# A change to a kernel

A Trainium2 kernel in Tile for eight cores. Each change is traced through the code before it is run; then its result is given, and at the end why.

## The inputs

From the reference program:

~~~python
kernel_name = 'mk_prb_d1_jaxref_r4_f7141c'
~~~

The reference program's inputs, by name, type and shape, before any split over the cores:

~~~text
L0_attn_input_tensor: bfloat16 [8, 512, 256]
L0_attn_ln_gamma: bfloat16 [256]
L0_attn_ln_beta: bfloat16 [256]
L0_attn_W_in: bfloat16 [256, 1160]
L0_attn_b_in: bfloat16 [1160]
L0_attn_A_log: bfloat16 [8]
L0_attn_D_skip: bfloat16 [8]
L0_attn_dt_bias: bfloat16 [8]
L0_attn_W_out: bfloat16 [512, 256]
L0_attn_b_out: bfloat16 [256]
L0_ffn_Wq: bfloat16 [256, 256]
L0_ffn_bq: bfloat16 [256]
L0_ffn_Wk: bfloat16 [256, 256]
L0_ffn_bk: bfloat16 [256]
L0_ffn_Wv: bfloat16 [256, 256]
L0_ffn_bv: bfloat16 [256]
L0_ffn_Wo: bfloat16 [256, 256]
L0_ffn_bo: bfloat16 [256]
L0_ffn_router_w: bfloat16 [256, 1]
L0_ffn_router_b: bfloat16 [1]
L0_ffn_W1: bfloat16 [4, 256, 1024]
L0_ffn_b1: bfloat16 [4, 1024]
L0_ffn_W2: bfloat16 [4, 1024, 256]
L0_ffn_b2: bfloat16 [4, 256]
L0_ffn_ln1_g: bfloat16 [256]
L0_ffn_ln1_b: bfloat16 [256]
L0_ffn_ln2_g: bfloat16 [256]
L0_ffn_ln2_b: bfloat16 [256]
~~~

## The kernel

This version passes the check below.

~~~python
from concourse import bass, mybir
from concourse.bass import MemoryType
BF = mybir.dt.bfloat16
F32 = mybir.dt.float32
F16 = mybir.dt.float16
I32 = mybir.dt.int32
ACT = mybir.ActivationFunctionType
OP = mybir.AluOpType
AX = mybir.AxisListType
EPS = 1e-5
def input_shard_spec():
    return {"L0_attn_input_tensor": (("core_a", "core_b", "hbm"), None, None)}
def bc(ap, dim, n):
    s = list(ap.shape)
    return ap.unsqueeze(dim).broadcast_to(s[:dim] + [n] + s[dim:])
def kernel(tc, ins, outs):
    nc = tc.nc
    V, S, T, G = nc.vector, nc.scalar, nc.tensor, nc.gpsimd
    A = {k[8:]: v for k, v in ins.items() if k.startswith("L0_attn_")}
    F = {k[7:]: v for k, v in ins.items() if k.startswith("L0_ffn_")}
    x_in = A["input_tensor"]
    import contextlib
    es = contextlib.ExitStack()
    with es:
        cst = es.enter_context(tc.tile_pool(name="cst", bufs=1))
        sm = es.enter_context(tc.tile_pool(name="sm", bufs=2))
        es_a = contextlib.ExitStack()
        pha = es_a.enter_context(tc.tile_pool(name="pha", bufs=1))
        wk = es_a.enter_context(tc.tile_pool(name="wk", bufs=2))
        def ct(shape, dt, name):
            return cst.tile(shape, dt, name=name, tag=name)
        def at(shape, dt, name):
            return pha.tile(shape, dt, name=name, tag=name)
        x_sb = ct([128, 4, 256], BF, "x_sb")
        def load_w(name, src, eng, kd, n):
            t = (at if name in ("win", "wq", "wkk", "wv", "wout") else ct)([128, kd, n], BF, name)
            eng.dma_start(out=t[:], in_=src.rearrange("(k p) n -> p k n", p=128))
            return t
        vr = ct([16, 128], BF, "vr")
        def row(r, src, n):
            nc.sync.dma_start(out=vr[r:r + n, :], in_=src.rearrange("(r c) -> r c", c=128))
        def bcast(name, src, n):
            t = ct([128, n], BF, name)
            nc.sync.dma_start(out=t[:], in_=bc(src, 0, 128))
            return t
        for tb in range(4):
            (nc.sync if tb % 2 == 0 else nc.scalar).dma_start(out=x_sb[:, tb, :], in_=x_in[0, tb * 128:(tb + 1) * 128, :])
        wq = load_w("wq", F["Wq"][:, :], nc.scalar, 2, 256)
        wkk = load_w("wkk", F["Wk"][:, :], nc.scalar, 2, 256)
        row(0, A["ln_gamma"][:], 2)
        row(2, A["ln_beta"][:], 2)
        row(6, F["bq"][:], 2)
        row(8, F["bk"][:], 2)
        row(10, F["bv"][:], 2)
        win = at([128, 2, 1160], BF, "win")
        nc.sync.dma_start(out=win[:, :, 1024:1160], in_=A["W_in"][:, 1024:1160].rearrange("(k p) n -> p k n", p=128))
        row(4, A["b_in"][1024:1152], 1)
        nc.sync.dma_start(out=vr[5:6, 0:64], in_=A["b_in"][1088:1152].unsqueeze(0))
        nc.sync.dma_start(out=vr[5:6, 64:128], in_=A["b_in"][1024:1088].unsqueeze(0))
        dtb_b = bcast("dtb_b", A["dt_bias"][:], 8)
        binc_b = bcast("binc_b", A["b_in"][1024:1160], 136)
        alog_b = bcast("alog_b", A["A_log"][:], 8)
        vr2 = ct([32, 128], BF, "vr2")
        wv = load_w("wv", F["Wv"][:, :], nc.sync, 2, 256)
        nc.sync.dma_start(out=win[:, :, 512:1024], in_=A["W_in"][:, 512:1024].rearrange("(k p) n -> p k n", p=128))
        dsk_b = bcast("dsk_b", A["D_skip"][:], 8)
        bin_b = bcast("bin_b", A["b_in"][512:1024], 512)
        brow = ct([128, 1024], BF, "brow")
        V.memset(brow[:], 0.0)
        nc.sync.dma_start(out=brow[0:1, 0:512], in_=A["b_in"][0:512].unsqueeze(0))
        nc.sync.dma_start(out=win[:, :, 0:512], in_=A["W_in"][:, 0:512].rearrange("(k p) n -> p k n", p=128))
        wo = load_w("wo", F["Wo"][:, :], nc.sync, 2, 256)
        wout = load_w("wout", A["W_out"][:, :], nc.sync, 4, 256)
        nc.sync.dma_start(out=brow[0:1, 512:768], in_=F["bo"][:].unsqueeze(0))
        nc.sync.dma_start(out=brow[0:1, 768:1024], in_=A["b_out"][:].unsqueeze(0))
        nc.sync.dma_start(out=brow[1:2, 768:1024], in_=F["ln2_b"][:].unsqueeze(0))
        g1_b = bcast("g1_b", F["ln1_g"][:], 256)
        b1l_b = bcast("b1l_b", F["ln1_b"][:], 256)
        g2_b = bcast("g2_b", F["ln2_g"][:], 256)
        rw_b = bcast("rw_b", F["router_w"].rearrange("a b -> (a b)"), 256)
        nc.sync.dma_start(out=vr2[:], in_=F["b1"].rearrange("e (r c) -> (e r) c", c=128))
        rb_b = bcast("rb_b", F["router_b"][:], 1)
        b2r = ct([128, 1024], BF, "b2r")
        V.memset(b2r[:], 0.0)
        nc.sync.dma_start(out=b2r[0:1, :], in_=F["b2"].rearrange("e n -> (e n)").unsqueeze(0))
        w1 = ct([128, 4, 2, 1024], BF, "w1")
        w2 = ct([128, 4, 8, 256], BF, "w2")
        for e in range(4):
            nc.sync.dma_start(out=w1[:, e], in_=F["W1"][e].rearrange("(k p) n -> p k n", p=128))
            nc.sync.dma_start(out=w2[:, e], in_=F["W2"][e].rearrange("(k p) n -> p k n", p=128))
        S.preload_act_table_set("natural_log_exp_and_others")
        one_bf = ct([128, 128], BF, "one_bf")
        V.memset(one_bf[:], 1.0)
        warm = ct([128, 512], BF, "warm")
        V.memset(warm[:], 1.0)
        one_h = ct([128, 128], F16, "one_h")
        V.memset(one_h[:], 1.0)
        ident = ct([128, 128], BF, "ident")
        G.affine_select(out=ident[:], in_=one_bf[:], pattern=[[-1, 128]], compare_op=OP.is_equal, fill=0.0, base=0, channel_multiplier=1)
        row0 = ct([128, 128], BF, "row0")
        G.affine_select(out=row0[:], in_=one_bf[:], pattern=[[0, 128]], compare_op=OP.is_ge, fill=0.0, base=0, channel_multiplier=-1)
        row1 = ct([128, 128], BF, "row1")
        G.affine_select(out=row1[:], in_=one_bf[:], pattern=[[0, 128]], compare_op=OP.is_ge, fill=0.0, base=1, channel_multiplier=-1)
        tri_bf = ct([128, 128], BF, "tri_bf")
        G.affine_select(out=tri_bf[:], in_=one_bf[:], pattern=[[1, 128]], compare_op=OP.is_ge, fill=0.0, base=0, channel_multiplier=-1)
        tri_h = ct([128, 128], F16, "tri_h")
        G.affine_select(out=tri_h[:], in_=one_h[:], pattern=[[1, 128]], compare_op=OP.is_ge, fill=0.0, base=0, channel_multiplier=-1)
        u_h = ct([128, 128], F16, "u_h")
        G.affine_select(out=u_h[:], in_=one_h[:], pattern=[[-1, 128]], compare_op=OP.is_gt, fill=0.0, base=0, channel_multiplier=1)
        hm = ct([128, 8], F32, "hm")
        V.memset(hm[:], 1.0)
        G.affine_select(out=hm[:], in_=hm[:], pattern=[[-16, 8]], compare_op=OP.is_ge, fill=0.0, base=0, channel_multiplier=1)
        G.affine_select(out=hm[:], in_=hm[:], pattern=[[16, 8]], compare_op=OP.is_ge, fill=0.0, base=15, channel_multiplier=-1)
        nhalf = ct([128, 8], F32, "nhalf")
        V.memset(nhalf[:], -0.5)
        def ln_stats(src, name, n):
            st = ct([128, n, 6], F32, name + "st")
            mv = ct([128, n, 2], F32, name + "mv")
            for i in range(n):
                V.bn_stats(out=st[:, i, :], in_=src(i))
            for i in range(n):
                V.bn_aggr(out=mv[:, i, :], in_=st[:, i, :])
            return mv
        psA = es_a.enter_context(tc.tile_pool(name="psA", bufs=3, space=MemoryType.PSUM))
        psS = es_a.enter_context(tc.tile_pool(name="psS", bufs=2, space=MemoryType.PSUM))
        psO = es_a.enter_context(tc.tile_pool(name="psO", bufs=1, space=MemoryType.PSUM))
        def pA(dt=F32, n=512):
            return psA.tile([128, n], dt, name="pA", tag="pA")
        wm = psS.tile([128, 4, 256], F32, name="sc", tag="sc")
        for i in range(14):
            T.matmul(wm[:, 0:2, :], lhsT=one_bf[:], rhs=warm[:], start=True, stop=True)
        mv = ln_stats(lambda i: x_sb[:, i, :], "x", 4)
        rs = ct([128, 8], F32, "rs")
        ve = ct([128, 8], F32, "ve")
        V.tensor_scalar(out=ve[:, 0:4], in0=mv[:, :, 1], scalar1=EPS, scalar2=None, op0=OP.add)
        V.scalar_tensor_tensor(out=ve[:, 4:8], in0=ve[:, 0:4], scalar=EPS, in1=mv[:, :, 1], op0=OP.mult, op1=OP.add)
        S.activation(out=ve[:], in_=ve[:], func=ACT.Ln)
        S.activation(out=rs[:], in_=ve[:], func=ACT.Exp, scale=-0.5)
        xn = ct([128, 4, 256], F32, "xn")
        xnb = at([128, 4, 256], BF, "xnb")
        nmb = at([128, 4, 256], BF, "nmb")
        for i in range(4):
            V.tensor_scalar(out=xnb[:, i, :], in0=x_sb[:, i, :], scalar1=mv[:, i, 0:1], scalar2=rs[:, i:i + 1], op0=OP.subtract, op1=OP.mult)
        xT = at([128, 2, 512], BF, "xT")
        uT = at([128, 2, 512], BF, "uT")
        for kd in range(2):
            pt = pA(BF, 1024)
            for tb in range(4):
                T.transpose(pt[:, tb * 128:(tb + 1) * 128], xnb[:, tb, kd * 128:(kd + 1) * 128], ident[:])
            S.copy(out=xT[:, kd, :], in_=pt[:, 0:512])
        vc = ct([128, 16], F32, "vc")
        pt = pA(BF, 1024)
        T.transpose(pt[:, 0:12], vr[0:12, :], ident[0:12, 0:12])
        V.tensor_copy(out=vc[:, 0:12], in_=pt[:, 0:12])
        b1c = ct([128, 32], F32, "b1c")
        def do_b1c():
            pt = pA(BF, 1024)
            T.transpose(pt[:, 0:32], vr2[:], ident[0:32, 0:32])
            V.tensor_copy(out=b1c[:], in_=pt[:, 0:32])
        bq4 = ct([128, 2], F32, "bq4")
        V.tensor_scalar(out=bq4[:], in0=vc[:, 6:8], scalar1=0.25, scalar2=None, op0=OP.mult)
        qT = at([128, 2, 512], BF, "qT")
        kT = at([128, 2, 512], BF, "kT")
        kz = at([128, 16, 512], BF, "kz")
        vaug = at([128, 4, 16, 17], BF, "vaug")
        G.memset(vaug[:], 1.0)
        def proj_fm(w, m):
            p = pA()
            for kd in range(2):
                T.matmul(p[:], lhsT=w[:, kd, m * 128:(m + 1) * 128], rhs=xT[:, kd, :], start=(kd == 0), stop=(kd == 1))
            return p
        def do_kz(h):
            V.tensor_scalar(out=kz[:, h, :], in0=kT[:, h // 8, :], scalar1=hm[:, h % 8:h % 8 + 1], scalar2=None, op0=OP.mult)
        def do_q(m):
            p = proj_fm(wq, m)
            S.activation(out=qT[:, m, :], in_=p[:], func=ACT.Identity, bias=bq4[:, m:m + 1], scale=0.25)
        def do_k(m):
            p = proj_fm(wkk, m)
            V.tensor_scalar(out=kT[:, m, :], in0=p[:], scalar1=vc[:, 8 + m:9 + m], scalar2=None, op0=OP.add)
        def do_v(kb):
            p = pA()
            for kd in range(2):
                T.matmul(p[:, 0:256], lhsT=xT[:, kd, kb * 128:(kb + 1) * 128], rhs=wv[:, kd, :], start=(kd == 0), stop=(kd == 1))
            S.copy(out=vaug[:, kb, :, 0:16], in_=p[:, 0:256].rearrange("p (h d) -> p h d", d=16))
        do_q(0)
        do_k(0)
        wmb = psO.tile([128, 2, 8, 17], F32, name="o", tag="o")
        wmf = wmb[:].rearrange("p a b c -> p (a b c)")
        for i in range(16):
            T.matmul(wmf[:, 0:256], lhsT=one_bf[:], rhs=warm[:, 0:256], start=True, stop=True)
        for h in range(3):
            do_kz(h)
        for i in range(4):
            V.tensor_scalar(out=nmb[:, i, :], in0=x_sb[:, i, :], scalar1=mv[:, i, 0:1], scalar2=rs[:, 4 + i:5 + i], op0=OP.subtract, op1=OP.mult)
        for kb in range(4):
            do_v(kb)
        for kd in range(2):
            pt = pA(BF, 1024)
            for tb in range(4):
                T.transpose(pt[:, tb * 128:(tb + 1) * 128], nmb[:, tb, kd * 128:(kd + 1) * 128], ident[:])
            S.activation(out=uT[:, kd, :], in_=pt[:, 0:512], func=ACT.Identity, scale=vc[:, kd:kd + 1], bias=vc[:, 2 + kd:3 + kd])
        btm = at([128, 4, 128], BF, "btm")
        G.memset(btm[:], 0.0)
        dtp = ct([128, 4, 8], F32, "dtp")
        dbias = ct([128, 8], F32, "dbias")
        V.tensor_tensor(out=dbias[:], in0=binc_b[:, 128:136], in1=dtb_b[:], op=OP.add)
        for tb in range(4):
            p = pA()
            for kd in range(2):
                T.matmul(p[:, 0:136], lhsT=uT[:, kd, tb * 128:(tb + 1) * 128], rhs=win[:, kd, 1024:1160], start=(kd == 0), stop=(kd == 1))
            V.tensor_tensor(out=dtp[:, tb, :], in0=p[:, 128:136], in1=dbias[:], op=OP.add)
            V.tensor_tensor(out=btm[:, tb, 0:64], in0=p[:, 0:64], in1=binc_b[:, 0:64], op=OP.add)
        aneg = ct([128, 8], F32, "aneg")
        S.activation(out=aneg[:], in_=alog_b[:], func=ACT.Exp)
        dab = ct([128, 32], F32, "dab")
        dtv = ct([128, 4, 8], F32, "dtv")
        dtf = dtp[:].rearrange("p a b -> p (a b)")
        V.scalar_tensor_tensor(out=dab[:], in0=dtf, scalar=-1.0, in1=dtf, op0=OP.mult, op1=OP.min)
        S.activation(out=dab[:], in_=dab[:], func=ACT.Exp)
        S.activation(out=dab[:], in_=dab[:], func=ACT.Ln, bias=1.0)
        V.scalar_tensor_tensor(out=dtv[:].rearrange("p a b -> p (a b)"), in0=dtf, scalar=0.0, in1=dab[:], op0=OP.max, op1=OP.add)
        dta = ct([128, 4, 8], F16, "dta")
        dtt = ct([128, 4, 8], F32, "dtt")
        V.tensor_tensor(out=dtt[:], in0=dtv[:], in1=bc(aneg[:], 1, 4), op=OP.mult)
        V.tensor_scalar(out=dta[:], in0=dtt[:], scalar1=-1.0, scalar2=-60000.0, op0=OP.mult, op1=OP.max)
        pd = pA()
        dflat = dta[:].rearrange("p a b -> p (a b)")
        T.matmul(pd[:, 0:32], lhsT=tri_h[:], rhs=dflat, start=True, stop=True)
        T.matmul(pd[:, 32:64], lhsT=u_h[:], rhs=dflat, start=True, stop=True)
        T.matmul(pd[:, 64:96], lhsT=one_h[:], rhs=dflat, start=True, stop=True)
        dec = ct([128, 3, 4, 8], F32, "dec")
        S.activation(out=dec[:].rearrange("p a b c -> p (a b c)"), in_=pd[:, 0:96], func=ACT.Exp)
        attn = ct([128, 4, 256], BF, "attn")
        aT = ct([128, 2, 512], BF, "aT")
        x1 = ct([128, 4, 256], F32, "x1")
        x1T = ct([128, 2, 512], BF, "x1T")
        keys = ct([128, 4], F32, "keys")
        msk = ct([128, 4, 4], F32, "msk")
        l1 = ct([128, 4, 2], F32, "l1")
        rs1 = ct([128, 4], F32, "rs1")
        def ln1_a(tb, ps):
            pt = ps(BF, 1024)
            for kd in range(2):
                T.transpose(pt[:, kd * 128:(kd + 1) * 128], attn[:, tb, kd * 128:(kd + 1) * 128], ident[:])
            for kd in range(2):
                V.tensor_scalar(out=aT[:, kd, tb * 128:(tb + 1) * 128], in0=pt[:, kd * 128:(kd + 1) * 128], scalar1=vc[:, 10 + kd:11 + kd], scalar2=None, op0=OP.add)
            p = ps()
            T.matmul(p[:, 0:256], lhsT=row0[:], rhs=brow[:, 512:768], start=True, stop=False)
            for kd in range(2):
                T.matmul(p[:, 0:256], lhsT=aT[:, kd, tb * 128:(tb + 1) * 128], rhs=wo[:, kd, :], start=False, stop=(kd == 1))
            V.tensor_tensor(out=x1[:, tb, :], in0=p[:, 0:256], in1=xn[:, tb, :], op=OP.add)
            st = sm.tile([128, 6], F32, name="st", tag="st")
            V.bn_stats(out=st[:], in_=x1[:, tb, :])
            V.bn_aggr(out=l1[:, tb, :], in_=st[:])
        def rstd(dst, mvs, n):
            v2 = sm.tile([128, 4], F32, name="v2", tag="v2")
            V.tensor_scalar(out=v2[:, 0:n], in0=mvs, scalar1=EPS, scalar2=None, op0=OP.add)
            G.tensor_tensor(out=dst, in0=v2[:, 0:n], in1=nhalf[:, 0:n], op=OP.pow)
        def ln1_b(tb, ps, x1b_on_act):
            V.scalar_tensor_tensor(out=x1[:, tb, :], in0=x1[:, tb, :], scalar=l1[:, tb, 0:1], in1=g1_b[:], op0=OP.subtract, op1=OP.mult)
            V.scalar_tensor_tensor(out=x1[:, tb, :], in0=x1[:, tb, :], scalar=rs1[:, tb:tb + 1], in1=b1l_b[:], op0=OP.mult, op1=OP.add)
            x1b = sm.tile([128, 256], BF, name="x1b", tag="x1b")
            if x1b_on_act:
                S.copy(out=x1b[:], in_=x1[:, tb, :])
            else:
                G.tensor_copy(out=x1b[:], in_=x1[:, tb, :])
            pt = ps(BF, 1024)
            for kd in range(2):
                T.transpose(pt[:, kd * 128:(kd + 1) * 128], x1b[:, kd * 128:(kd + 1) * 128], ident[:])
            dst = x1T[:, :, tb * 128:(tb + 1) * 128]
            src = pt[:, 0:256].rearrange("p (k t) -> p k t", k=2)
            if x1b_on_act:
                S.copy(out=dst, in_=src)
            else:
                V.tensor_copy(out=dst, in_=src)
            kj = sm.tile([128, 256], F32, name="kj", tag="kj")
            V.scalar_tensor_tensor(out=kj[:], in0=x1[:, tb, :], scalar=1.0, in1=rw_b[:], op0=OP.mult, op1=OP.mult, accum_out=keys[:, tb:tb + 1])
        def router(half):
            hs = slice(half * 2, half * 2 + 2)
            kk = sm.tile([128, 2], F32, name="kk", tag="kk")
            V.tensor_scalar(out=kk[:], in0=keys[:, hs], scalar1=rb_b[:, 0:1], scalar2=None, op0=OP.add)
            ki = sm.tile([128, 2], I32, name="ki", tag="ki")
            kf = sm.tile([128, 2], F32, name="kf", tag="kf")
            gt = sm.tile([128, 2], F32, name="gt", tag="gt")
            V.tensor_copy(out=ki[:], in_=kk[:])
            V.tensor_copy(out=kf[:], in_=ki[:])
            V.tensor_tensor(out=gt[:], in0=kf[:], in1=kk[:], op=OP.is_gt)
            V.tensor_tensor(out=ki[:], in0=kf[:], in1=gt[:], op=OP.subtract)
            V.tensor_scalar(out=ki[:], in0=ki[:], scalar1=3, scalar2=None, op0=OP.bitwise_and)
            V.tensor_copy(out=kf[:], in_=ki[:])
            for e in range(4):
                V.tensor_scalar(out=msk[:, e, hs], in0=kf[:], scalar1=float(e), scalar2=None, op0=OP.is_equal)
        fill = []
        wcb = at([128, 2, 128], BF, "wcb")
        G.tensor_copy(out=wcb[:, :, 0:64], in_=win[:, :, 1088:1152])
        G.tensor_copy(out=wcb[:, :, 64:128], in_=win[:, :, 1024:1088])
        bT = at([128, 512], BF, "bT")
        cT = at([128, 512], BF, "cT")
        G.memset(bT[64:128, :], 0.0)
        def do_bc():
            p = pA()
            for kd in range(2):
                T.matmul(p[:], lhsT=win[:, kd, 1024:1152], rhs=uT[:, kd, :], start=(kd == 0), stop=(kd == 1))
            V.tensor_scalar(out=bT[0:64, :], in0=p[0:64, :], scalar1=vc[0:64, 4:5], scalar2=None, op0=OP.add)
            p = pA()
            for kd in range(2):
                T.matmul(p[:], lhsT=wcb[:, kd, :], rhs=uT[:, kd, :], start=(kd == 0), stop=(kd == 1))
            V.tensor_scalar(out=cT[:], in0=p[:], scalar1=vc[:, 5:6], scalar2=None, op0=OP.add)
        xs = at([128, 4, 512], BF, "xs")
        sz = at([128, 4, 512], BF, "sz")
        dtx = at([128, 4, 512], BF, "dtx")
        dtxe = at([128, 4, 512], BF, "dtxe")
        xd = at([128, 4, 512], BF, "xd")
        ded = ct([128, 4, 8], F32, "ded")
        def hv(ap):
            return ap.rearrange("p (h d) -> p h d", d=64)
        def do_xs(tb):
            if tb == 0:
                V.tensor_tensor(out=ded[:], in0=dec[:, 1], in1=dtv[:], op=OP.mult)
            p = pA()
            for kd in range(2):
                T.matmul(p[:], lhsT=uT[:, kd, tb * 128:(tb + 1) * 128], rhs=win[:, kd, 512:1024], start=(kd == 0), stop=(kd == 1))
            V.tensor_tensor(out=xs[:, tb, :], in0=p[:], in1=bin_b[:], op=OP.add)
            G.tensor_tensor(out=hv(dtx[:, tb, :]), in0=hv(xs[:, tb, :]), in1=bc(dtv[:, tb, :], 2, 64), op=OP.mult)
            G.tensor_tensor(out=hv(dtxe[:, tb, :]), in0=hv(xs[:, tb, :]), in1=bc(ded[:, tb, :], 2, 64), op=OP.mult)
            G.tensor_tensor(out=hv(xd[:, tb, :]), in0=hv(xs[:, tb, :]), in1=bc(dsk_b[:], 2, 64), op=OP.mult)
        def do_z(tb):
            p = pA()
            T.matmul(p[:], lhsT=row0[:], rhs=brow[:, 0:512], start=True, stop=False)
            for kd in range(2):
                T.matmul(p[:], lhsT=uT[:, kd, tb * 128:(tb + 1) * 128], rhs=win[:, kd, 0:512], start=False, stop=(kd == 1))
            th = wk.tile([128, 512], BF, name="th", tag="th")
            S.activation(out=th[:], in_=p[:], func=ACT.Tanh, scale=0.5)
            V.scalar_tensor_tensor(out=sz[:, tb, :], in0=th[:], scalar=1.0, in1=p[:], op0=OP.add, op1=OP.mult)
        yT = at([128, 4, 512], BF, "yT")
        ss = {"bf": None, "f": None}
        drs = {}
        def do_dr(c):
            drs[c] = wk.tile([128, 8, 128], F16, name="dr", tag="dr")
            G.tensor_tensor(out=drs[c][:], in0=bc(tri_h[:], 1, 8), in1=bc(dta[:, c, :], 2, 128), op=OP.mult)
        gms = {}
        Ls = {}
        Ms = {}
        ys = {}
        def do_gm(c):
            cs = slice(c * 128, (c + 1) * 128)
            pg = pA()
            T.matmul(pg[:, 0:128], lhsT=bT[:, cs], rhs=cT[:, cs], start=True, stop=True)
            gms[c] = wk.tile([128, 128], BF, name="gm", tag="gm")
            V.tensor_tensor(out=gms[c][:], in0=pg[:, 0:128], in1=tri_bf[:], op=OP.mult)
        def do_L(c, hh):
            if hh == 0:
                Ls[c] = wk.tile([128, 8, 128], BF, name="L", tag="L")
                Ms[c] = wk.tile([128, 8, 128], BF, name="M", tag="M")
            L, M = Ls[c], Ms[c]
            pl = pA()
            T.matmul(pl[:], lhsT=u_h[:], rhs=drs[c][:, hh * 4:hh * 4 + 4, :].rearrange("p a b -> p (a b)"), start=True, stop=True)
            S.activation(out=L[:, hh * 4:hh * 4 + 4, :].rearrange("p a b -> p (a b)"), in_=pl[:], func=ACT.Exp)
            V.tensor_tensor(out=M[:, hh * 4:hh * 4 + 4, :], in0=L[:, hh * 4:hh * 4 + 4, :], in1=bc(gms[c][:], 1, 4), op=OP.mult)
        def do_y(c):
            py = pA()
            for h in range(8):
                T.matmul(py[:, h * 64:(h + 1) * 64], lhsT=Ms[c][:, h, :], rhs=dtx[:, c, h * 64:(h + 1) * 64], start=True, stop=True)
            ys[c] = wk.tile([128, 512], BF, name="y", tag="y")
            V.tensor_tensor(out=ys[c][:], in0=py[:], in1=xd[:, c, :], op=OP.add)
        def do_inter(c):
            y = ys[c]
            if c > 0:
                pi = pA()
                T.matmul(pi[:], lhsT=cT[:, c * 128:(c + 1) * 128], rhs=ss["bf"][:], start=True, stop=True)
                yi = wk.tile([128, 512], BF, name="yi", tag="yi")
                V.tensor_tensor(out=hv(yi[:]), in0=hv(pi[:]), in1=bc(dec[:, 0, c, :], 2, 64), op=OP.mult)
                V.tensor_tensor(out=y[:], in0=y[:], in1=yi[:], op=OP.add)
            V.tensor_tensor(out=y[:], in0=y[:], in1=sz[:, c, :], op=OP.mult)
        def do_yT(c):
            pt = pA(BF, 1024)
            for j in range(4):
                T.transpose(pt[:, j * 128:(j + 1) * 128], ys[c][:, j * 128:(j + 1) * 128], ident[:])
            V.tensor_scalar(out=yT[:, :, c * 128:(c + 1) * 128], in0=pt[:, 0:512].rearrange("p (j t) -> p j t", j=4), scalar1=0.5, scalar2=None, op0=OP.mult)
        def do_state(c):
            ps = pA()
            T.matmul(ps[:], lhsT=btm[:, c, :], rhs=dtxe[:, c, :], start=True, stop=True)
            nf = wk.tile([128, 512], F32, name="st_f", tag="st_f")
            nb = wk.tile([128, 512], BF, name="st_bf", tag="st_bf")
            if ss["f"] is None:
                V.tensor_copy(out=nf[:], in_=ps[:])
            else:
                tmp = wk.tile([128, 512], F32, name="sttmp", tag="sttmp")
                G.tensor_tensor(out=hv(tmp[:]), in0=hv(ss["f"][:]), in1=bc(dec[:, 2, c, :], 2, 64), op=OP.mult)
                V.tensor_tensor(out=nf[:], in0=tmp[:], in1=ps[:], op=OP.add)
            G.tensor_copy(out=nb[:], in_=nf[:])
            ss["f"], ss["bf"] = nf, nb
        base = ct([128, 4, 256], F32, "base")
        xx = at([128, 4, 256], F32, "xx")
        def do_xn(i):
            G.tensor_scalar(out=xn[:, i, :], in0=x_sb[:, i, :], scalar1=mv[:, i, 0:1], scalar2=rs[:, i:i + 1], op0=OP.subtract, op1=OP.mult)
        def do_xx(i):
            G.tensor_tensor(out=xx[:, i, :], in0=x_sb[:, i, :], in1=xn[:, i, :], op=OP.add)
        def do_base(tb):
            p = pA()
            T.matmul(p[:, 0:256], lhsT=row1[:], rhs=brow[:, 768:1024], start=True, stop=False)
            for j in range(4):
                T.matmul(p[:, 0:256], lhsT=yT[:, j, tb * 128:(tb + 1) * 128], rhs=wout[:, j, :], start=False, stop=(j == 3))
            V.tensor_tensor(out=base[:, tb, :], in0=p[:, 0:256], in1=xx[:, tb, :], op=OP.add)
        f = fill.append
        f(lambda: (do_q(1), do_k(1), do_dr(0)))
        f(lambda: do_bc())
        def chunk_steps(c):
            return [
                lambda: do_xs(c),
                lambda: do_gm(c),
                lambda: (do_z(c), do_xn(c)),
                lambda: do_L(c, 0),
                lambda: (do_L(c, 1), do_dr(c + 1) if c < 3 else None),
                lambda: do_y(c),
                lambda: do_inter(c),
                lambda: (do_yT(c), do_xx(c)),
            ] + ([lambda: do_state(c)] if c < 3 else []) + [lambda: do_base(c)]
        for c in range(4):
            fill += chunk_steps(c)
        late = [
            lambda: ln1_a(0, pA),
            lambda: (ln1_a(1, pA), rstd(rs1[:, 0:2], l1[:, 0:2, 1], 2)),
            lambda: ln1_b(0, pA, False),
            lambda: ln1_b(1, pA, False),
            lambda: (router(0), do_b1c()),
        ]
        pos = 30
        for k, st in enumerate(late):
            fill.insert(pos + 2 * k, st)
        o_sb = ct([128, 4, 16], F32, "o_rz")
        ptp = es_a.enter_context(tc.tile_pool(name="ptp", bufs=4))
        nfill = len(fill)
        done = 0
        prev = None
        def do_pv(half, h, o, pt):
            g = h // 8
            for q in range(2):
                for kb in range(4):
                    T.matmul(o[:, q, h % 8, :], lhsT=pt[:, kb, q * 128:(q + 1) * 128], rhs=vaug[:, kb, h, :], start=(kb == 0), stop=(kb == 3))
            if h % 8 == 7:
                qs = slice(half * 2, half * 2 + 2)
                V.reciprocal(out=o_sb[:, qs, g * 8:g * 8 + 8], in_=o[:, :, :, 16])
                if half == 1 and g == 1:
                    check_z()
                V.tensor_tensor(out=attn[:, qs, g * 128:(g + 1) * 128].rearrange("p q (h d) -> p q h d", d=16), in0=o[:, :, :, 0:16], in1=bc(o_sb[:, qs, g * 8:g * 8 + 8], 3, 16), op=OP.mult)
        lim = ct([128, 2], F32, "lim")
        bad = ct([128, 1], F32, "bad")
        badb = ct([128, 1], BF, "badb")
        def check_z():
            z = o_sb[:].rearrange("p a b -> p (a b)")
            V.tensor_reduce(out=lim[:, 0:1], in_=z, axis=AX.X, op=OP.max)
            V.tensor_reduce(out=lim[:, 1:2], in_=z, axis=AX.X, op=OP.min)
            V.tensor_scalar(out=bad[:], in0=lim[:, 1:2], scalar1=1e-30, scalar2=None, op0=OP.is_lt)
            V.scalar_tensor_tensor(out=badb[:], in0=lim[:, 0:1], scalar=1e20, in1=bad[:], op0=OP.is_gt, op1=OP.add)
        for half in range(2):
            for h in range(16):
                if h % 8 == 0:
                    o = psO.tile([128, 2, 8, 17], F32, name="o", tag="o")
                if half == 0 and h + 3 < 16:
                    do_kz(h + 3)
                sc = psS.tile([128, 4, 256], F32, name="sc", tag="sc")
                for kb in range(4):
                    T.matmul(sc[:, kb, :], lhsT=kz[:, h, kb * 128:(kb + 1) * 128], rhs=qT[:, h // 8, half * 256:(half + 1) * 256], start=True, stop=True)
                pt = ptp.tile([128, 4, 256], BF, name="pt", tag="pt")
                S.activation(out=pt[:], in_=sc[:], func=ACT.Exp)
                ci = half * 16 + h
                do_pv(half, h, o, pt)
                want = min(nfill, ((ci + 1) * nfill + 30) // 31)
                if half == 0:
                    want = min(want, 28)
                while done < want:
                    fill[done]()
                    done += 1
        while done < nfill:
            fill[done]()
            done += 1
        pz = pA()
        T.matmul(pz[0:1, 0:1], lhsT=one_bf[:, 0:1], rhs=badb[:], start=True, stop=True)
        bint = ct([1, 1], I32, "bint")
        V.tensor_copy(out=bint[:], in_=pz[0:1, 0:1])
        rv = nc.values_load(bint[0:1, 0:1], min_val=0, max_val=256)
        with tc.If(rv > 0, preferred_fallthrough_block=False):
            with tc.For_i(0, 8, 1) as h8:
                for m in range(2):
                    hd = h8 + m * 8
                    of = psO.tile([128, 2, 8, 17], F32, name="o", tag="o")
                    for qb in range(4):
                        sc = psS.tile([128, 4, 256], F32, name="sc", tag="sc")
                        sf = sc[:].rearrange("p a b -> p (a b)")
                        T.matmul(sf[:, 0:512], lhsT=qT[:, m, qb * 128:(qb + 1) * 128], rhs=kz[:, bass.ds(hd, 1), :].rearrange("p a b -> p (a b)"), start=True, stop=True)
                        nm = ptp.tile([128, 1], F32, name="nm", tag="nm")
                        V.tensor_reduce(out=nm[:], in_=sf[:, 0:512], axis=AX.X, op=OP.max, negate=True)
                        pt = ptp.tile([128, 4, 256], BF, name="pt", tag="pt")
                        pf = pt[:].rearrange("p a b -> p (a b)")
                        S.activation(out=pf[:, 0:512], in_=sf[:, 0:512], func=ACT.Exp, bias=nm[:, 0:1])
                        tp = pA(BF, 1024)
                        for kb in range(4):
                            T.transpose(tp[:, kb * 128:(kb + 1) * 128], pf[:, kb * 128:(kb + 1) * 128], ident[:])
                        V.tensor_copy(out=pf[:, 512:1024], in_=tp[:, 0:512])
                        for kb in range(4):
                            T.matmul(of[:, 0, qb, :], lhsT=pf[:, 512 + kb * 128:512 + (kb + 1) * 128], rhs=vaug[:, kb, bass.ds(hd, 1), :].rearrange("p a b -> p (a b)"), start=(kb == 0), stop=(kb == 3))
                    rz = ptp.tile([128, 4], F32, name="rz", tag="rz")
                    V.reciprocal(out=rz[:], in_=of[:, 0, 0:4, 16])
                    V.tensor_tensor(out=attn[:, :, bass.ds(hd * 16, 16)], in0=of[:, 0, 0:4, 0:16], in1=bc(rz[:], 2, 16), op=OP.mult)
            for tb in range(2):
                ln1_a(tb, pA)
            rstd(rs1[:, 0:2], l1[:, 0:2, 1], 2)
            for tb in range(2):
                ln1_b(tb, pA, False)
            router(0)
        es_a.close()
        psB = es.enter_context(tc.tile_pool(name="psB", bufs=4, space=MemoryType.PSUM))
        psW = es.enter_context(tc.tile_pool(name="psW", bufs=3, space=MemoryType.PSUM))
        hp = es.enter_context(tc.tile_pool(name="hp", bufs=2))
        def pB(dt=F32, n=512):
            return psB.tile([128, n], dt, name="pB", tag="pB")
        for tb in (2, 3):
            ln1_a(tb, pB)
        rstd(rs1[:, 2:4], l1[:, 2:4, 1], 2)
        for tb in (2, 3):
            ln1_b(tb, pB, True)
        router(1)
        mine = ct([128, 4, 256], BF, "mine")
        l2 = ct([128, 4, 2], F32, "l2")
        rs2 = ct([128, 4], F32, "rs2")
        def ffn(half):
            hs = slice(half * 256, half * 256 + 256)
            for e in range(4):
                hT = hp.tile([128, 8, 256], BF, name="hT", tag="hT")
                for f2 in range(4):
                    p = pB()
                    for i in range(2):
                        f = f2 * 2 + i
                        for kd in range(2):
                            T.matmul(p[:, i * 256:(i + 1) * 256], lhsT=w1[:, e, kd, f * 128:(f + 1) * 128], rhs=x1T[:, kd, hs], start=(kd == 0), stop=(kd == 1))
                    for i in range(2):
                        f = f2 * 2 + i
                        col = b1c[:, e * 8 + f:e * 8 + f + 1]
                        if f2 % 2 == 0 or e == 1:
                            S.activation(out=hT[:, f, :], in_=p[:, i * 256:(i + 1) * 256], func=ACT.Relu, bias=col)
                        else:
                            V.tensor_scalar(out=hT[:, f, :], in0=p[:, i * 256:(i + 1) * 256], scalar1=col, scalar2=0.0, op0=OP.add, op1=OP.max)
                for q in range(2):
                    tb = half * 2 + q
                    p = psW.tile([128, 256], F32, name="pW", tag="pW")
                    T.matmul(p[:], lhsT=row0[:], rhs=b2r[:, e * 256:(e + 1) * 256], start=True, stop=False)
                    for f in range(8):
                        T.matmul(p[:], lhsT=hT[:, f, q * 128:(q + 1) * 128], rhs=w2[:, e, f, :], start=False, stop=(f == 7))
                    V.scalar_tensor_tensor(out=x1[:, tb, :], in0=p[:], scalar=msk[:, e, tb:tb + 1], in1=x1[:, tb, :], op0=OP.mult, op1=OP.add)
        def ln2(tb):
            st = sm.tile([128, 6], F32, name="st", tag="st")
            V.bn_stats(out=st[:], in_=x1[:, tb, :])
            V.bn_aggr(out=l2[:, tb, :], in_=st[:])
            rstd(rs2[:, tb:tb + 1], l2[:, tb, 1:2], 1)
            V.scalar_tensor_tensor(out=x1[:, tb, :], in0=x1[:, tb, :], scalar=l2[:, tb, 0:1], in1=g2_b[:], op0=OP.subtract, op1=OP.mult)
            V.scalar_tensor_tensor(out=mine[:, tb, :], in0=x1[:, tb, :], scalar=rs2[:, tb:tb + 1], in1=base[:, tb, :], op0=OP.mult, op1=OP.add)
        ffn(0)
        ln2(0)
        ln2(1)
        ffn(1)
        ln2(2)
        ln2(3)
        every = ct([128, 8, 4, 256], BF, "every")
        ev = every[:].rearrange("p r t d -> p r (t d)")
        with tc.collective(replica_groups=[list(range(8))], shared_outs=[ev], sems=1) as cc:
            (recv,) = cc.sems
            inc = cc.remote_dma_broadcast_einops(ev, mine[:].rearrange("p t d -> p (t d)"), remote_sem=recv, repeat="R p f -> S p R f")
            cc.wait_inc(recv, inc, acquire=[ev])
        for r in range(8):
            nc.sync.dma_start(out=outs[0][r].rearrange("(t p) d -> p t d", p=128), in_=every[:, r])
~~~

## The check

Each version is built for the chip and then run in the instruction-level simulator with its race detector on. The run must end, and the outputs must be finite and agree with the reference within bounds. A version can fail by a data race, a semaphore race, a deadlock, NaN or inf, wrong values, a read of memory that it has not written, or a refusal by the build. The simulator fills memory that was never written with NaN and refuses most reads of bytes that still belong to an earlier tile. Tile gives a tile its slot at its first write; tiles of one tag take their slots in the order in which the code first writes them, while other ready work may be reordered; a deadlock over slots is found when the kernel is built. The race detector takes semaphore waits and drains, with what follows from them, as order. Queue order serves between TensorE's matmuls and transposes, except in the row-tile case below; on another engine it does not order a compute instruction's write after an earlier compute instruction's read, whatever the distance. It also counts as data races, when nothing orders them, two engines on one PSUM bank and 32-partition quadrant, reads included; two matmuls from different row tiles of one tiling mode into one bank and quadrant; and two Pool instructions in which different Q7 cores both read or both write the same 16 partitions, the cores being counted from each operand's start partition. A wait on an engine's compute instruction covers its earlier compute instructions. Most reads of SBUF or PSUM bytes last written under another tensor's name are refused, padding included.

## Change 1, to the kernel above

~~~diff
--- before.py
+++ after.py
@@ -1,5 +1,7 @@
 from concourse import bass, mybir
 from concourse.bass import MemoryType
+from concourse.libnrt import PhysicalAddress, physical_to_logical_core_id
+from concourse.replica_groups import get_dma_mask_from_physical
 BF = mybir.dt.bfloat16
 F32 = mybir.dt.float32
 F16 = mybir.dt.float16
@@ -13,12 +15,19 @@
 def bc(ap, dim, n):
     s = list(ap.shape)
     return ap.unsqueeze(dim).broadcast_to(s[:dim] + [n] + s[dim:])
+def to_rank0(arm):
+    rank = arm.logical % 8
+    chip = arm.pa.phys - arm.pa.phys % 8
+    (dst,) = [c for c in range(chip, chip + 8) if physical_to_logical_core_id(c, arm.node_id_4) == arm.logical - rank]
+    pa = PhysicalAddress.from_phys(dst, node_id=arm.node_id_4)
+    return rank, pa, (0xFFFF if rank == 0 else get_dma_mask_from_physical(arm.pa.phys, dst))
 def kernel(tc, ins, outs):
     nc = tc.nc
     V, S, T, G = nc.vector, nc.scalar, nc.tensor, nc.gpsimd
     A = {k[8:]: v for k, v in ins.items() if k.startswith("L0_attn_")}
     F = {k[7:]: v for k, v in ins.items() if k.startswith("L0_ffn_")}
     x_in = A["input_tensor"]
+    pid = nc.sync.partition_id()
     import contextlib
     es = contextlib.ExitStack()
     with es:
@@ -515,39 +524,34 @@
         hp = es.enter_context(tc.tile_pool(name="hp", bufs=2))
         def pB(dt=F32, n=512):
             return psB.tile([128, n], dt, name="pB", tag="pB")
-        for tb in (2, 3):
-            ln1_a(tb, pB)
-        rstd(rs1[:, 2:4], l1[:, 2:4, 1], 2)
-        for tb in (2, 3):
-            ln1_b(tb, pB, True)
-        router(1)
         mine = ct([128, 4, 256], BF, "mine")
         l2 = ct([128, 4, 2], F32, "l2")
         rs2 = ct([128, 4], F32, "rs2")
-        def ffn(half):
+        def ffn(half, e):
             hs = slice(half * 256, half * 256 + 256)
-            for e in range(4):
-                hT = hp.tile([128, 8, 256], BF, name="hT", tag="hT")
-                for f2 in range(4):
-                    p = pB()
-                    for i in range(2):
-                        f = f2 * 2 + i
-                        for kd in range(2):
-                            T.matmul(p[:, i * 256:(i + 1) * 256], lhsT=w1[:, e, kd, f * 128:(f + 1) * 128], rhs=x1T[:, kd, hs], start=(kd == 0), stop=(kd == 1))
-                    for i in range(2):
-                        f = f2 * 2 + i
-                        col = b1c[:, e * 8 + f:e * 8 + f + 1]
-                        if f2 % 2 == 0 or e == 1:
-                            S.activation(out=hT[:, f, :], in_=p[:, i * 256:(i + 1) * 256], func=ACT.Relu, bias=col)
-                        else:
-                            V.tensor_scalar(out=hT[:, f, :], in0=p[:, i * 256:(i + 1) * 256], scalar1=col, scalar2=0.0, op0=OP.add, op1=OP.max)
-                for q in range(2):
-                    tb = half * 2 + q
-                    p = psW.tile([128, 256], F32, name="pW", tag="pW")
-                    T.matmul(p[:], lhsT=row0[:], rhs=b2r[:, e * 256:(e + 1) * 256], start=True, stop=False)
-                    for f in range(8):
-                        T.matmul(p[:], lhsT=hT[:, f, q * 128:(q + 1) * 128], rhs=w2[:, e, f, :], start=False, stop=(f == 7))
-                    V.scalar_tensor_tensor(out=x1[:, tb, :], in0=p[:], scalar=msk[:, e, tb:tb + 1], in1=x1[:, tb, :], op0=OP.mult, op1=OP.add)
+            hT = hp.tile([128, 8, 256], BF, name="hT", tag="hT")
+            for f2 in range(4):
+                p = pB()
+                for i in range(2):
+                    f = f2 * 2 + i
+                    for kd in range(2):
+                        T.matmul(p[:, i * 256:(i + 1) * 256], lhsT=w1[:, e, kd, f * 128:(f + 1) * 128], rhs=x1T[:, kd, hs], start=(kd == 0), stop=(kd == 1))
+                for i in range(2):
+                    f = f2 * 2 + i
+                    col = b1c[:, e * 8 + f:e * 8 + f + 1]
+                    if i == 0 or (half == 0 and e == 0):
+                        S.activation(out=hT[:, f, :], in_=p[:, i * 256:(i + 1) * 256], func=ACT.Relu, bias=col)
+                    else:
+                        V.tensor_scalar(out=hT[:, f, :], in0=p[:, i * 256:(i + 1) * 256], scalar1=col, scalar2=0.0, op0=OP.add, op1=OP.max)
+            for q in range(2):
+                tb = half * 2 + q
+                p = psW.tile([128, 256], F32, name="pW", tag="pW")
+                T.matmul(p[:], lhsT=row0[:], rhs=b2r[:, e * 256:(e + 1) * 256], start=True, stop=False)
+                for f in range(8):
+                    T.matmul(p[:], lhsT=hT[:, f, q * 128:(q + 1) * 128], rhs=w2[:, e, f, :], start=False, stop=(f == 7))
+                V.scalar_tensor_tensor(out=x1[:, tb, :], in0=p[:], scalar=msk[:, e, tb:tb + 1], in1=x1[:, tb, :], op0=OP.mult, op1=OP.add)
+        every = ct([128, 4, 8, 256], BF, "every")
+        cc = es.enter_context(tc.collective(replica_groups=[list(range(8))], shared_outs=[every[:]], sems=4))
         def ln2(tb):
             st = sm.tile([128, 6], F32, name="st", tag="st")
             V.bn_stats(out=st[:], in_=x1[:, tb, :])
@@ -555,17 +559,24 @@
             rstd(rs2[:, tb:tb + 1], l2[:, tb, 1:2], 1)
             V.scalar_tensor_tensor(out=x1[:, tb, :], in0=x1[:, tb, :], scalar=l2[:, tb, 0:1], in1=g2_b[:], op0=OP.subtract, op1=OP.mult)
             V.scalar_tensor_tensor(out=mine[:, tb, :], in0=x1[:, tb, :], scalar=rs2[:, tb:tb + 1], in1=base[:, tb, :], op0=OP.mult, op1=OP.add)
-        ffn(0)
+            for arm in tc.SwitchCoreId([mybir.EngineType.Pool]):
+                rank, pa, mask = to_rank0(arm)
+                cc.remote_dma(every[:, tb, rank, :], mine[:, tb, :], remote_sem=cc.sems[tb], pid=pa.pnc, routing_id=pa.rid, dma_engine_mask=mask)
+            cc.wait_inc(cc.sems[tb], 96, acquire=[every[:, tb]])
+            with tc.If(pid == 0):
+                nc.sync.dma_start(out=outs[0][:, tb * 128:(tb + 1) * 128, :].rearrange("r p d -> p r d"), in_=every[:, tb])
+        for tb in (2, 3):
+            ln1_a(tb, pB)
+        rstd(rs1[:, 2:4], l1[:, 2:4, 1], 2)
+        ffn(0, 0)
+        for tb in (2, 3):
+            ln1_b(tb, pB, True)
+        router(1)
+        for e in range(1, 4):
+            ffn(0, e)
         ln2(0)
         ln2(1)
-        ffn(1)
+        for e in range(4):
+            ffn(1, e)
         ln2(2)
         ln2(3)
-        every = ct([128, 8, 4, 256], BF, "every")
-        ev = every[:].rearrange("p r t d -> p r (t d)")
-        with tc.collective(replica_groups=[list(range(8))], shared_outs=[ev], sems=1) as cc:
-            (recv,) = cc.sems
-            inc = cc.remote_dma_broadcast_einops(ev, mine[:].rearrange("p t d -> p (t d)"), remote_sem=recv, repeat="R p f -> S p R f")
-            cc.wait_inc(recv, inc, acquire=[ev])
-        for r in range(8):
-            nc.sync.dma_start(out=outs[0][r].rearrange("(t p) d -> p t d", p=128), in_=every[:, r])
~~~

### Trace

1. The hunks, in order.
   - Imports: three names for physical core addresses and DMA masks.
   - `to_rank0(arm)`: finds the physical core of rank 0 on the same chip and returns the rank, that address and an engine mask.
   - `pid = nc.sync.partition_id()`: one value for the Sync engine.
   - The `ln1_a`/`ln1_b`/`router(1)` block for tb 2 and 3 moves down, around `ffn(0, 0)`.
   - `ffn(half)` becomes `ffn(half, e)`. The ScalarE/VectorE split of the Relu goes from whole `f2` tiles to `i` within one `pB` bank.
   - `every` becomes `[128, 4, 8, 256]` and is requested earlier. The collective opens earlier, with 4 semaphores, inside `es`.
   - `ln2(tb)` gains a per-core send, a wait of 96, and a store under `tc.If(pid == 0)`.
   - The broadcast, its wait and the eight stores go.

2. Space and shapes. The old `every` has 8·4·256 bf16 elements per partition, 16384 bytes; the new one has 4·8·256, the same 16384 bytes. `hT` keeps its tag, shape and 2 buffers. PSUM after `es_a.close()` is 4 `pB` banks plus 3 `pW` banks, 7 of 8. `pB(BF, 1024)` is 2048 bytes, one bank. No size grows.

3. Is `ffn(0, 0)` too early? It reads `x1T[:, kd, 0:256]`, `b1c`, `msk[:, 0, 0:2]` and `x1[:, 0:2]`. `x1T` columns 0–255 come from `ln1_b(0)` and `ln1_b(1)`. `msk[:, :, 0:2]` comes from `router(0)` and `b1c` from `do_b1c()`. All of these sit in `late`, emptied before this point, and the fallback branch rewrites the same bytes for tb 0 and 1. `ffn(1, e)` reads columns 256–511 and `msk[:, e, 2:4]`, which `ln1_b(2)`, `ln1_b(3)` and `router(1)` write earlier in the code. Each read has its writer ahead of it.

4. `ln1_b(2)` and `ln1_b(3)` now come after `ffn(0, 0)`. They need `rs1[:, 2:4]`, written by `rstd` ahead of it. The `pB` tiles are first written in code order: `ln1_a` takes two per tb, `ffn(0, 0)` takes four, `ln1_b` one per tb. With four slots, the fifth tile waits for the first tile's readers, `V.tensor_scalar` into `aT`, whose inputs are already produced. No tile waits on one written later.

5. The Relu split. For f2=0, `half=1`, `p` is one bank. ScalarE reads `p[:, 0:256]` because `i == 0`, and VectorE reads `p[:, 256:512]`. The Trainium skill's PSUM page says two engines in one bank and quadrant collide, even on disjoint columns and even when both only read. Can the two reads overlap? Both go through the same tile `p`, and Tile serializes any same-bank pair of different engines within a tensor. That is stated for the pair whatever its kind, so the second reader gets a wait. For half 0, e 0 both reads are on ScalarE. The two halves of `hT` have disjoint rows `f`, and the second matmul reads all eight after both engines. The split costs overlap, not order.

6. The accumulation groups in that bank: i=0 has `start` at kd=0 and finishes at kd=1 before i=1 starts. The second `start` clears the bits of the bank, but the first group has no further matmul and its data stays. The `pW` chain is row0, then f=0..7 with `stop` at 7, as before.

7. The expert sum. `x1[:, tb]` receives e=0 from `ffn(0, 0)`, then e=1, 2, 3 for half 0, and e=0..3 for half 1. Every expert is added once per half. `ln1_b` for tb 2 and 3 rewrites only those rows, before `ffn(1, 0)`. The values stay the same.

8. Layout of the result. Rank r sends `mine[:, tb, :]`, `[128, 256]`, to `every[:, tb, r, :]` on rank 0. The store views `outs[0][:, tb*128:(tb+1)*128, :]` as `p r d`, `[128, 8, 256]`, against `every[:, tb]`, `[128, 8, 256]`. Row p of block tb of rank r lands at token tb·128+p. The four tb cover 512 tokens, and the innermost run is 256 contiguous elements.

9. The count 96. Does it match eight senders? Rank 0 uses mask 0xFFFF, 16 engines. The other seven must then give 80, which is not a multiple of 7. The skill's overview gives two dies with four cores each. With 16 engines for the three cores of rank 0's die and 8 for the four across it, the sum is 16 + 48 + 32 = 96. The body of `get_dma_mask_from_physical` is left out, so this is consistent, not proved. If the sum is 96, the wait passes only after every sender's last increment. Each tb has its own semaphore, so block 1's increments cannot fill block 0's count.

10. Ranks 1 to 7. All arms target rank 0, so their own `cc.sems[tb]` gets no increment. `cc.wait_inc(cc.sems[tb], 96, acquire=[every[:, tb]])` stands outside the `If`. Does it block them? The call names no engine. It names bytes, `acquire=[every[:, tb]]`, and the only reader of those bytes is the store under `tc.If(pid == 0)`. If the wait is carried by the acquiring reader, the other ranks skip it. If it is emitted as an instruction of its own on every core, ranks 1 to 7 stop at 0 of 96. The printed lines do not contain its body, so this stays open as the main risk.

11. Buffers across cores. `every` is in `shared_outs`, and the collective is opened before any `ln2` and closed with `es`. Each `every[:, tb, r]` is written once and read once, with no reuse. `mine[:, tb]` is written once before its send. Only rank 0 stores the output; whether other ranks' copies are compared is not shown.

12. Weighing. The arithmetic, tile order and PSUM sharing hold. The riskiest new access is the store of `every[:, tb]`, which the `acquire` in `wait_inc` with 96 increments orders behind all eight sends. A hang on ranks 1 to 7 is the strongest alternative, followed by unwritten outputs there. Since the wait names bytes read only inside the rank 0 branch, the forecast is a narrow pass.

Verdict before the run: it passes the check (chance of passing: 56 in 100).

### Result

The version deadlocked.

~~~text
concourse.bass_interp.DeadlockException: Deadlock detected!
 Core 1 deadlocked waiting for Sem97 (barrier_Pool_Activation_PE_DVE_SP_release), sem=0 is_ge 1 in instruction I-8738
 Core 1 deadlocked waiting for Sem97 (barrier_Pool_Activation_PE_DVE_SP_release), sem=0 is_ge 1 in instruction I-8740
~~~

## Trying a fix

The message puts core 1 at `Sem97`, an all-engine barrier release still at 0 where `is_ge 1` is asked, in I-8738 and I-8740. Some engine therefore likely never reached the barrier. Every arm sends to rank 0, so `cc.sems[tb]` on ranks 1 to 7 gains nothing. Yet change 1 put `cc.wait_inc(cc.sems[tb], 96, acquire=[every[:, tb]])` outside every arm, announcing 96 on all cores. The call itself executes nothing, and only rank 0 runs the store, but the kernel's end waits for every announced count, so core 1 stays at 0 of 96. Step 10 weighed a hang only for a separate wait instruction. The repair announces 96 for rank 0 alone. The Pool switch already supplies `rank` per arm, and its join pads the other arms' counts.

~~~diff
--- before.py
+++ after.py
@@ -563,5 +563,6 @@
                 rank, pa, mask = to_rank0(arm)
                 cc.remote_dma(every[:, tb, rank, :], mine[:, tb, :], remote_sem=cc.sems[tb], pid=pa.pnc, routing_id=pa.rid, dma_engine_mask=mask)
-            cc.wait_inc(cc.sems[tb], 96, acquire=[every[:, tb]])
+                if rank == 0:
+                    cc.wait_inc(cc.sems[tb], 96, acquire=[every[:, tb]])
             with tc.If(pid == 0):
                 nc.sync.dma_start(out=outs[0][:, tb * 128:(tb + 1) * 128, :].rearrange("r p d -> p r d"), in_=every[:, tb])
~~~

Only rank 0's arm now announces 96. The store after the join waits for the largest count over the arms, so it still follows all eight sends, and ranks 1 to 7 are padded and can end. No buffer grows. The open risks are the total of 96, which rests on an unprinted mask function although core 0 is not in the message, a race involving the padding, and outputs left unwritten on seven cores. A pass is more likely than not. Chance of passing: 77 in 100.

The patched version passed the check.

The pass confirms that the 96 announced on ranks 1 to 7 caused the hang, and that rank 0 reaches at least 96; it does not show how the masks divide the increments. The patch cures the fault: the false counts are gone, rank 0's store still waits for all eight sends, and nothing of the change is given up. The seven cores' unwritten outputs did not fail the check. The patched version was not run on a chip.

## Why change 1 failed

The rule that decides the case comes from the tools' source: at the end of a Tile kernel every announced count is waited for, whether or not a reader acquires it. Before the change the broadcast wrote to every core, so each core's announced count was met there.

A chip would likely hang too: the end wait is part of the program, and no instruction of the failing version raises those semaphores on ranks 1 to 7 (not run).

The trace in hindsight. Step 10 went wrong. It rightly saw that ranks 1 to 7 get no increment, then weighed only two places for the wait: "If the wait is carried by the acquiring reader, the other ranks skip it", or an instruction of its own at the call. Step 12 took a skipped reader for a discharged count. No step followed core 1 to the end of the kernel, where the 96 announced on eight cores would have stood against senders aimed at one.

Step 11, "Each `every[:, tb, r]` is written once and read once", holds for rank 0 only; the other ranks' `every` is neither written nor read.

Step 9's split 16 + 48 + 32 was fitted to the constant and stays unproved, as the step itself says.

To carry over. When a change alters which cores a send reaches, compare, for each core, the count that `wait_inc` announces there with the increments that reach it. Announce on each core only a count that reaches it, for instance in that core's arm: skipping the acquiring read does not discharge it at the end of the kernel.
